# A change to a kernel

A Trainium2 kernel in raw Bass. Each change is traced through the code before it is run; then its result is given, and at the end why.

## The inputs

From the reference program:

~~~python
kernel_name = 'mk_conv_attn_hybrid_d2_conv_nchw128_r2_bd0cf8'
~~~

The reference program's inputs, by name, type and shape:

~~~text
x: float32 [16, 64, 56, 56]
L0_conv_w2: float32 [64, 64, 1, 3]
L0_conv_p6w: float32 [1, 64, 7, 1]
L0_conv_w7: float32 [64, 1, 1, 5]
L0_conv_w8: float32 [64, 1, 5, 5]
L0_conv_p9w: float32 [1, 1, 7, 64]
L1_attn_mask: bool [4, 2048]
L1_attn_wq_w: float32 [1024, 64]
L1_attn_wq_b: float32 [1024]
L1_attn_wk_w: float32 [1024, 64]
L1_attn_wk_b: float32 [1024]
L1_attn_wv_w: float32 [1024, 64]
L1_attn_wv_b: float32 [1024]
L1_attn_dense_w: float32 [64, 1024]
L1_attn_dense_b: float32 [64]
L1_ffn_gate_w: float32 [32, 64]
L1_ffn_gate_b: float32 [32]
L1_ffn_weight1: float32 [32, 65, 256]
L1_ffn_weight2: float32 [32, 257, 64]
~~~

## The kernel

This version passes the check below. Parts that the changes do not touch are left out, as marked.

~~~python
import math
import concourse.bass as bass
from concourse import mybir
from contextlib import ExitStack
F32, F16, BF16 = mybir.dt.float32, mybir.dt.float16, mybir.dt.bfloat16
ALU = mybir.AluOpType
ACT = mybir.ActivationFunctionType
AX = mybir.AxisListType
P = 128
IMAGES, C, H, W = 16, 64, 56, 56
S = H * W
PAIRS = IMAGES // 2
HEADS = 16
FEAT = HEADS * C
NCHUNK = FEAT // P
ROWS = 8
PIX = ROWS * W
NPIX = S // PIX
TILES = (S + P - 1) // P
LAST = S - (TILES - 1) * P
GROUP = 2 * PIX // P
GROUPS = [(g, min(GROUP, TILES - g)) for g in range(0, TILES, GROUP)]
NG = len(GROUPS)
SUB = PIX // 2
COLGROUP = 8
STEPS = 2 * NPIX
# ... lines 27 to 50 left out
HALVES = (slice(0, C), slice(C, P))
# ... lines 52 to 64 left out
LN_EPS, GN_EPS, DEN_EPS = 1e-5, 1e-5, 1e-5
# ... lines 66 to 72 left out
    def __init__(self, sem, per_pair, setup=0, unit=1):
        self.sem, self.per, self.setup, self.unit = sem, per_pair, setup, unit
    def first(self, n):
        return self.sem, n * self.unit
    def at(self, pair, n):
        return self.sem, pair * (self.per * self.unit) + (self.setup + n) * self.unit
    def after(self, n):
        return self.sem, (self.setup + PAIRS * self.per + n) * self.unit
def program(nc, x, w2, p6w, w7, w8, p9w, wq_w, wq_b, wk_w, wk_b, wv_w, wv_b, dense_w, dense_b,
# ... lines 82 to 84 left out
    with ctx:
        ctx.enter_context(nc.allow_non_contiguous_dma(reason="small weights"))
        def sb(name, shape, dtype=F32):
            return ctx.enter_context(nc.sbuf_tensor(name, shape, dtype))
# ... lines 89 to 93 left out
        def g_window(row, col, rows):
            at = 4 + row * PITCH + col
            return G[:, at:at + rows * PITCH].rearrange("p (h w) -> p h w", w=PITCH)[:, :, 0:W]
        T2 = arena[:, S + GSIZE:].rearrange("p (h w) -> p h w", w=PADW2)
        QSIZE = NCHUNK * PIX
        region = sb("region", [P, COLS * P + 2 * S])
        Q = [region[:, i * QSIZE:(i + 1) * QSIZE].rearrange("p (c n) -> p c n", n=PIX) for i in range(3)]
# ... lines 101 to 104 left out
        KT = region[:, QSIZE + 4 * FEAT:QSIZE + 7 * FEAT].rearrange("p (b f) -> p b f", b=3)
        LG = region[0:C, COLS * P:COLS * P + S]
        WT = region[:, COLS * P:COLS * P + TILES * C].rearrange("p (t e) -> p t e", e=C)
        EW = region[0:C, COLS * P + S:COLS * P + 2 * S]
        Y = sb("Y", [P, S])
        un2 = sb("un2", [P, TILES * P])
        UN = {1: un1.rearrange("p (g c) -> p g c", c=C),
              2: un2[:, :].rearrange("p (g c) -> p g c", c=C)}
        UT = {1: un1.rearrange("p (t c) -> p t c", c=P), 2: un2[:, :].rearrange("p (t c) -> p t c", c=P)}
        SQ = sb("SQ", [P, 2 * GROUP, C])
        UHL = sb("UHL", [P, 2 * TILES, 2, C], F16)
        plane = sb("plane", [P, S])
        UTS = [plane[:, i * S // 2:(i + 1) * S // 2].bitcast(F16) for i in range(2)]
        U2 = plane[:, :]
        small = sb("small", [P, S])
        MW = [small[:, i * FEAT:(1 + i) * FEAT].rearrange("p (c o) -> p c o", o=P) for i in range(2)]
        KK = [small[:, 2 * FEAT + i * NCHUNK * STRIP:2 * FEAT + (i + 1) * NCHUNK * STRIP]
              .rearrange("p (c m) -> p c m", m=STRIP) for i in range(2)]
        uhl = UHL[:, :, :, :].rearrange("p g s c -> p (g s c)")
        L2 = uhl.bitcast(F32)[0:C, 0:S]
        PRODUCT = [uhl.bitcast(F32)[:, i * 2 * PIX:(i + 1) * 2 * PIX] for i in range(3)]
        EQ = sb("EQ", [P, 2, 2, PIX])
        WKH, WKL, WQH, WQL = (sb(n, [P, FEAT], F16) for n in ("WKH", "WKL", "WQH", "WQL"))
        BD = sb("BD", [P, HEADS, P + 2])
        D7 = sb("D7", [P, C])
# ... lines 130 to 149 stand in the diff
        W7C = sb("W7C", [P, 5])
        DBC = sb("DBC", [P, 1])
        GBC = sb("GBC", [C, 1])
        EPS = sb("EPS", [P, 1])
        NEG1 = sb("NEG1", [P, 1])
        BS = sb("BS", [P, NPIX, 6])
        MV = sb("MV", [P, 8])
        ST = sb("ST", [P, 2, 4, 2 * GROUP])
        MX = sb("MX", [C, 12])
        ps = {a: ctx.enter_context(nc.psum_tensor(f"ps_{a}", [P, 512 * (2 if a in "ABC" else 1)], F32))
              for a in "ABCDE"}
        turn = [0]
        def misc():
            turn[0] += 1
            return "ABC"[turn[0] % 3]
        def front_uses(first=0):
            return [(("t2", n), misc()) for n in range(first, NPIX)]
        def back_uses(routing):
            uses = [(("ucol", g), misc()) for g in range(len(COLGROUPS))]
            uses += [("t3", "D")]
            uses += [(("wt", g), misc()) for g in range(2)] if routing else []
            uses += [("t3t", misc())] + ([("pool", "E")] if routing else [])
            for g in range(NG):
                uses += [(("conv", g), misc())]
                uses += [(("yt", g - 1), misc())] if g in (1, 2) else []
                uses += [(("uts", i, 0), misc()) for i in range(2)] if g == 2 else []
            return uses
        def pair_uses(last):
# ... lines 178 to 188 left out
            for j in range(ALL_SLOTS):
# ... lines 190 to 193 left out
                uses += [(("dsum", (j - SUM_LAG) // 4), "E")] if slot_of_step(j, SUM_LAG) else []
# ... lines 195 to 202 left out
        final_uses += [(("add", q, n), "ABC"[(q * NPIX + n) % 3]) for q in range(PAIRS) for n in range(NPIX)]
# ... lines 204 to 220 left out
        class Here:
# ... lines 222 to 227 left out
            def area(self, key):
                return ps[order[self.span, key][0]]
# ... lines 230 to 244 left out
            def empty(self, key):
                return emptied_s[order[self.span, key][0]].sem, 1
# ... lines 247 to 250 left out
        def passed(eng):
            eng.sem_inc(waits_passed.sem, 1)
        loaded = signal("loaded", setup=1, unit=16 * 26)
        zeroed = signal("zeroed", setup=1)
        vstep = signal("vstep", per_pair=VLOOP, setup=VSETUP)
# ... lines 256 to 277 left out
        gstep = signal("gstep", 3 * STEPS)
        split_ready = signal("split_ready", STEPS)
# ... lines 280 to 317 left out
        lower, upper = slice(0, C), slice(C, P)
        ew = slice(COLS * P + S, COLS * P + 2 * S)
# ... lines 320 to 327 left out
        def _(sp):
            loads = [(IDN[:], ident_c), (AVG[:], avg_c), (CST[:], cst_c), (CS[:], cs_c)]
# ... lines 330 to 333 left out
            for i in range(2):
                half = slice(i * C, (i + 1) * C)
# ... lines 336 to 351 left out
            def pair_of_images(here):
                pair = here.pair
                for w in here.all_before():
                    sp.wait_ge(*w)
                    passed(sp)
# ... lines 357 to 361 left out
                passed(sp)
# ... lines 363 to 391 left out
            last_load(4)
            for w in end.all_emptied([("eo", 0), ("eo", 1)]):
                sp.wait_ge(*w)
            sp.dma_start(o_keep, EO).then_inc(o_stored.sem, 16)
            sp.wait_ge(*o_stored.after(1))
            sp.wait_ge(*od_zeroed.after(1))
            o_v = o_keep.rearrange("(q i) e o -> i e q o", i=2)
            for first, half in ((0, C), (2, 0), (4, C), (6, 0)):
                for i in range(2):
                    at, qs = half + i * EXPERTS, slice(first, first + 2)
                    sp.dma_start(OD[at:at + EXPERTS, qs, i * C:(i + 1) * C],
                                 o_v[i][:, qs]).then_inc(od_loaded.sem, 16)
            for k in range(PAIRS):
                b, n = last_buffer(k)
                q = LAST_ORDER[k]
                for w in end.all_emptied([("add", k, n) for n in range(NPIX)]):
                    sp.wait_ge(*w)
                sp.dma_start(out_v[q * P:(q + 1) * P, :], LT[b]).then_inc(last_out[b].sem, 16)
                if 2 <= k < PAIRS - BACK + 1:
                    last, turns = last_buffer(k - 1)
                    sp.wait_ge(*last_out[last].after(turns))
                    last_load(k - 1 + BACK)
            for b in range(1 + BACK):
                sp.wait_ge(*last_out[b].after(sum(last_buffer(k)[0] == b for k in range(PAIRS))))
        @block.gpsimd
# ... lines 417 to 423 stand in the diff
            pool.memset(ST[:, :, :, :], 1.0).then_inc(zeroed.sem, 1)
            pool.memset(arena[:, S:], 0.0)
            pool.memset(small[:, 2 * FEAT:], 0.0)
            for u in (region, un2):
                pool.memset(u[:, (TILES - 1) * P:TILES * P], 0.0)
            pool.memset(PT[:, :, :], 1.0).then_inc(zeroed.sem, 1)
            pool.wait_ge(*loaded.first(1))
            def pair_of_images(here):
                pair = here.pair
                for k in range(KTILES):
                    i, t = divmod(k, TILES)
                    if i == 0 and t % GROUP == 0:
                        pool.wait_ge(*un1_ready.at(pair, t // GROUP + 1))
                    if k >= 3:
                        pool.wait_ge(*products_done(k - 3, here))
                    r = tile_rows(t)
                    pool.tensor_tensor(
                        out=UA[0:r, k % 3], op=ALU.mult,
                        in0=UN[1][0:r, 2 * t + i:2 * t + i + 1, :].broadcast_to([r, 2, C]),
                        in1=CS[0:r, t, :].unsqueeze(2).broadcast_to([r, 2, C]),
                    ).then_inc(ua_ready.sem, 1)
                def tap_sum(m):
                    cut = slice(m % POOL_UNITS * 2 * PIX, (m % POOL_UNITS + 1) * 2 * PIX)
                    if m >= POOL_UNITS:
                        pool.wait_ge(*pool_taps.at(pair + 1, m - POOL_UNITS + 1))
                        passed(pool)
                    pool.wait_ge(*product_ready.at(pair + 1, m + 1))
                    pool.tensor_tensor(out=X[:, cut], in0=X[:, cut], in1=PRODUCT[m % 3],
                                       op=ALU.add).then_inc(pool_taps.sem, 1)
                def split(s):
                    pool.wait_ge(*recip_ready.at(pair, s + 1))
                    if s >= 2:
# ... lines 456 to 474 stand in the diff
                    if here.span == "loop" and POOL_LAG <= j < POOL_LAG + POOL_PIECES:
                        tap_sum(j - POOL_LAG)
            with pool.Fori(0, PAIRS - 1) as pair:
                pair_of_images(Here("loop", pair))
            pair_of_images(Here("last", PAIRS - 1))
            pool.wait_ge(*Here("last").emptied("pool"))
            pool.memset(OD, 0.0).then_inc(od_zeroed.sem, 1)
        @block.scalar
        def _(act):
            act.wait_ge(*zeroed.first(1))
            act.wait_ge(*loaded.first(1))
            def group_norm(here):
                act.wait_ge(*here.filled("gvar"))
                act.activation(MV[:, 6:7], here.area("gvar")[:, 0:1], ACT.Sqrt, bias=EPS[:, 0:1])\
                    .then_inc(*here.empty("gvar"))
            def front(here, chunks):
                for n in chunks:
                    key = ("t2", n)
                    act.wait_ge(*here.filled(key))
                    act.activation(T2[:, 3 + n * ROWS:3 + (n + 1) * ROWS, 2:2 + W],
                                   here.area(key)[:, 0:PIX].rearrange("p (h w) -> p h w", w=W),
                                   ACT.Copy).then_inc(*here.empty(key))
            def tokens(here, which, g):
                key, (t, m) = ({1: "yt", 2: "yt2"}[which], g), GROUPS[g]
                act.wait_ge(*here.filled(key))
# ... lines 500 to 504 left out
                ins.then_inc(*here.empty(key))
# ... lines 506 to 515 left out
            def split_tokens(here, g):
                for i in range(2):
# ... lines 518 to 520 left out
                    act.activation(UTS[i][:, t * P:t * P + n], here.area(key)[:, 0:512].bitcast(F16)[:, 0:n],
                                   ACT.Copy).then_inc(*here.empty(key))
            def routing_weights(here):
                for g in range(2):
# ... lines 525 to 531 left out
                    ins.then_inc(*here.empty(key))
            def back(here, pair, routing):
                for g, (j, m) in enumerate(COLGROUPS):
                    key = ("ucol", g)
                    act.wait_ge(*here.filled(key))
                    act.activation(UCOL[0:HALFP, j:j + m, :],
                                   here.area(key)[0:HALFP, 0:m * P].rearrange("p (j c) -> p j c", c=P),
                                   ACT.Copy).then_inc(*here.empty(key))
# ... lines 540 to 563 left out
            def products_out(here, i):
                for b in range(1 + i):
# ... lines 566 to 568 left out
                    act.activation(AT[i][:, b * wide:(b + 1) * wide], here.area(key)[:, 0:wide], ACT.Copy)\
                        .then_inc(*here.empty(key))
            def pair_of_images(here):
# ... lines 572 to 591 left out
                for j in range(ALL_SLOTS):
                    if j < SLOTS:
                        key = ("qp", *divmod(j, 4))
                        act.wait_ge(*here.filled(key))
                        act.activation(EQ[:, j % 2], here.area(key)[:, :]
                                       .rearrange("p (c n) -> p c n", c=2)[:, :, 0:PIX],
# ... lines 598 to 607 left out
                for g, (t, m) in enumerate(GROUPS):
                    key, n = ("u2", g), min(S - t * P, m * P)
                    act.wait_ge(*here.filled(key))
                    act.activation(U2[:, t * P:t * P + n], here.area(key)[:, 0:n], ACT.Copy)\
                        .then_inc(*here.empty(key))
                for n in range(NPIX):
                    key = ("lg", n)
                    act.wait_ge(*here.filled(key))
                    act.activation(LG[:, n * PIX:(n + 1) * PIX], here.area(key)[0:C, 0:PIX], ACT.Identity,
                                   bias=GBC[:, 0:1]).then_inc(*here.empty(key))
# ... lines 618 to 632 left out
            act.activation(HID, end.area("hid")[:, :].rearrange("p (a e b) -> p a e b", a=2, b=IMAGES),
                           ACT.Gelu).then_inc(*end.empty("hid"))
        @block.vector
        def _(dve):
            links = [0]
            now = [vstep.first]
            def link(ins):
                links[0] += 1
                ins.then_inc(vstep.sem, 1)
                dve.wait_ge(*now[0](links[0]))
            for a in "DE":
                dve.sem_inc(emptied_s[a].sem, 1)
            dve.wait_ge(*zeroed.first(1))
            dve.wait_ge(*loaded.first(1))
            for n, one in (("k", 1.0), ("q", 1.0), ("v", 0.0)):
                w = WNAT[n]
                link(dve.tensor_copy(ST[:, 0, 0, 0:NCHUNK], w[:, :, 0, C - 1]))
                link(dve.tensor_tensor(out=w[:, :, 0, :], in0=w[:, :, 0, :], op=ALU.subtract,
                                       in1=ST[:, 0, 0, 0:NCHUNK].unsqueeze(2).broadcast_to([P, NCHUNK, C])))
                link(dve.tensor_scalar(w[:, :, 0, C - 1], WB[n], one, None, ALU.add))
                dve.tensor_copy(w[:, :, 1, :], w[:, :, 0, :]).then_inc(prepared.sem, 1)
            for k in range(3):
                for i in range(2):
                    half = slice(i * C, (i + 1) * C)
                    link(dve.tensor_copy(W2B[half, k, i, :], W2N[half, :, k]))
            dve.tensor_copy(IDH[:, :], IDN[:, :]).then_inc(prepared.sem, 1)
            link(dve.tensor_scalar(P9T[:, :, :], P9N, CORR_SCALE, None, ALU.mult))
            for half in HALVES:
                link(dve.tensor_scalar(D7[half, :], IDN[half, half], W7C[half, 2:3], None, ALU.mult))
                link(dve.tensor_tensor(
                    out=DIAG[half], op=ALU.mult,
                    in0=IDN[half, half].unsqueeze(1).broadcast_to([C, DIAGONALS, C]),
# ... lines 665 to 678 stand in the diff
            link(dve.tensor_copy(BD[:, :, P], IDN[:, C - 1:C].broadcast_to([P, HEADS])))
            link(dve.tensor_copy(BD[:, :, P + 1], IDN[:, P - 1:P].broadcast_to([P, HEADS])))
            start = Here("setup")
            for n, hi, lo in (("wk", WKH, WKL), ("wq", WQH, WQL)):
                dve.wait_ge(*start.filled(n))
                link(dve.tensor_copy(hi[:, :], start.area(n)[:, :]))
                dve.tensor_tensor(out=lo[:, :], in0=start.area(n)[:, :], in1=hi[:, :], op=ALU.subtract)\
                    .then_inc(*start.empty(n))
            dve.wait_ge(*start.filled("wd"))
            dve.tensor_copy(WDT, start.area("wd")[:, 0:NCHUNK * C].rearrange("p (c o) -> p c o", o=C))\
                .then_inc(*start.empty("wd"))
            dve.wait_ge(*start.filled("vd"))
            for s in range(2):
                vd = start.area("vd")[:, s * 512:(s + 1) * 512].rearrange("p (h j r) -> p h j r", h=8, r=TURN)
                for j in range(STRIPS):
                    at = j * STRIP
                    link(dve.tensor_copy(BD[0:C, s:HEADS:2, at:at + TURN], vd[0:C, :, j]))
                    ins = dve.tensor_copy(BD[C:P, s:HEADS:2, at + TURN:at + STRIP], vd[C:P, :, j])
            ins.then_inc(*start.empty("vd"))
            dve.wait_ge(*start.filled("w2"))
            dve.tensor_copy(W2T[:, :, :], start.area("w2")[:, 0:3 * P].rearrange("p (k o) -> p k o", k=3))\
                .then_inc(*start.empty("w2"))
            dve.wait_ge(*start.filled("gw"))
            dve.tensor_copy(GWT[:, :], start.area("gw")[:, 0:C]).then_inc(*start.empty("gw"))
            dve.wait_ge(*zeroed.first(2))
            def group_norm(pair, n):
                if n == 0:
                    dve.wait_ge(*x_loaded.at(pair, 1))
                dve.bn_stats(out=BS[:, n, :], in_=X[:, n * PIX:(n + 1) * PIX]).then_inc(stats.sem, 1)
                if n == NPIX - 1:
                    dve.wait_ge(*stats.at(pair, NPIX))
                    passed(dve)
                    dve.bn_aggr(out=MV[:, 0:2], in_=BS[:, :, :]).then_inc(gn_mean.sem, 1)
            def group_norm_variance(here):
                dve.wait_ge(*here.filled("gmean"))
                link(dve.tensor_copy(MV[:, 2:3], here.area("gmean")[:, 0:1]))
                link(dve.tensor_tensor(out=MV[:, 3:4], in0=MV[:, 0:1], in1=MV[:, 2:3], op=ALU.subtract))
                link(dve.tensor_tensor(out=MV[:, 4:5], in0=MV[:, 3:4], in1=MV[:, 3:4], op=ALU.mult))
                dve.tensor_tensor(out=MV[:, 5:6], in0=MV[:, 4:5], in1=MV[:, 1:2], op=ALU.add)\
                    .then_inc(*here.empty("gmean"))
            def group_norm_apply(here):
                dve.wait_ge(*here.emptied("gvar"))
                link(dve.reciprocal(MV[:, 7:8], MV[:, 6:7]))
                dve.tensor_scalar(g_window(4, 0, H), X.rearrange("p (h w) -> p h w", w=W),
                                  MV[:, 2:3], MV[:, 7:8], ALU.subtract, ALU.mult).then_inc(g_ready.sem, 1)
            piece = [0]
            def depthwise(here, pair, count, limit=PIECES):
                first = here.span == "setup"
                end = min(piece[0] + count, FIRST_PIECES if first else limit)
                for m in range(piece[0], end):
# ... lines 729 to 745 left out
                    rows = min(2 * ROWS, H - row)
                    if which == 8:
                        window, w = g_window(row + 2 * (k // 5), 2 * (k % 5) - 4, rows), W8C
                    else:
                        window, w = T2[:, row + 3:row + rows + 3, k:k + W], W7C
# ... lines 751 to 753 left out
                    chunk = X[:, row * W:(row + rows) * W].rearrange("p (h w) -> p h w", w=W)
                    dve.scalar_tensor_tensor(out=chunk, in0=window, scalar=w[:, k:k + 1], in1=chunk,
                                             op0=ALU.mult, op1=ALU.add).then_inc(taps_done.sem, 1)
                piece[0] = end
            def taps(here):
                dve.wait_ge(*here.filled("t3"))
                t3 = here.area("t3")[:, 0:4 * C].rearrange("p (i c) -> p i c", i=4)
                link(dve.tensor_copy(OS[:, 0, 0:3 * C], here.area("t3")[:, C:4 * C]))
                for i in range(4):
                    k = 3 - i
                    ins = dve.scalar_tensor_tensor(out=L10[:, k, :], in0=t3[:, i, :], scalar=P6[:, k:k + 1],
                                                   in1=P9T[:, k, :], op0=ALU.mult, op1=ALU.mult)
                link(ins)
                dve.tensor_tensor(out=L10[:, 3, :], in0=L10[:, 3, :], in1=D7[:, :], op=ALU.add)\
                    .then_inc(*here.empty("t3"))
                dve.wait_ge(*here.filled("t3t"))
                for i in range(1, 4):
                    k = 3 + i
                    ins = dve.scalar_tensor_tensor(
                        out=L10[:, k, :], in0=here.area("t3t")[:, (i - 1) * C:i * C], scalar=P6[:, k:k + 1],
                        in1=P9T[:, k, :], op0=ALU.mult, op1=ALU.mult)
                ins.then_inc(*here.empty("t3t"))
            def conv_residual(here, pair, g):
                key, (parts, rows) = ("conv", g), CONV_PARTS[g]
# ... lines 778 to 781 left out
                for b, row in enumerate(parts):
                    cut = slice(row * W, (row + rows) * W)
                    for i in range(2):
                        ins = dve.tensor_tensor(
                            out=Y[HALVES[i], cut], in0=here.area(key)[HALVES[i ^ b], i * 512:i * 512 + rows * W],
                            in1=X[HALVES[i], cut], op=ALU.add)
                ins.then_inc(*here.empty(key))
            def norm_part(here, which, sums, g, part):
# ... lines 790 to 792 left out
                if part == 0:
                    dve.wait_ge(*here.emptied(({1: "yt", 2: "yt2"}[which], g)))
                    link(dve.tensor_reduce(out=st[:, 0], in_=u, axis=AX.X, op=ALU.add))
                    link(dve.tensor_scalar(st[:, 3], st[:, 0], 1.0 / C, None, ALU.mult))
                elif part == 1:
                    link(dve.tensor_tensor(out=u, in0=u, in1=st[:, 3].unsqueeze(2).broadcast_to([P, 2 * m, C]),
                                           op=ALU.subtract))
                elif part == 2:
                    link(dve.tensor_tensor(out=SQ[:, 0:2 * m, :], in0=u, in1=u, op=ALU.mult))
                else:
                    dve.tensor_reduce(out=st[:, 1], in_=SQ[:, 0:2 * m, :], axis=AX.X, op=ALU.add)\
# ... lines 804 to 807 left out
            def norm_scale(which, std, pair, g):
# ... lines 809 to 812 left out
                link(dve.reciprocal(st[:, 3], st[:, 2]))
                return dve.tensor_tensor(out=u, in0=u, op=ALU.mult,
                                         in1=st[:, 3].unsqueeze(2).broadcast_to([P, 2 * m, C]))
            def norm1_scale(pair, g):
                t, m = GROUPS[g]
                link(norm_scale(1, ln1_std, pair, g))
# ... lines 819 to 825 left out
            def routing(here):
                for w in here.all_emptied([("lg", n) for n in range(NPIX)]):
                    dve.wait_ge(*w)
                passed(dve)
                if here.span == "loop":
                    dve.wait_ge(*pool_taps.at(here.pair + 1, POOL_PIECES))
                    passed(dve)
                link(dve.max(out=MX[:, 0:8], in_=LG))
                dve.tensor_scalar(MX[:, 8:9], MX[:, 0:1], -1.0, None, ALU.mult).then_inc(lmax_ready.sem, 1)
                dve.match_replace(out=L2, in_to_replace=MX[:, 0:8], in_values=LG, imm_value=LOW)\
                    .then_inc(l2_ready.sem, 1)
            def shares(here):
                dve.wait_ge(*exp_ready.at(here.pair, 2))
                link(dve.tensor_tensor(out=EW, in0=EW, in1=L2, op=ALU.subtract))
                link(dve.reciprocal(MX[:, 10:11], MX[:, 9:10]))
                dve.tensor_scalar(EW, EW, MX[:, 10:11], None, ALU.mult).then_inc(w_ready.sem, 1)
            def pooled(here):
# ... lines 843 to 847 left out
                ins.then_inc(*here.empty("pool"))
# ... lines 849 to 869 left out
            def k_features(here, k):
# ... lines 871 to 875 left out
                    dve.wait_ge(*products_done(k - 3, here))
                dve.scalar_tensor_tensor(out=KT[0:r, k % 3], in0=E[0:r, k % 2], scalar=1.0,
                                         in1=here.area(key)[0:r, :], op0=ALU.min, op1=ALU.max)\
                    .then_inc(*here.empty(key))
            def head_matrices(here, i):
                for g in range(2):
                    key = ("m", i, g)
                    dve.wait_ge(*here.filled(key))
                    m = here.area(key)[:, :].rearrange("p (c n) -> p c n", n=256)
                    dve.tensor_copy(MW[i][:, 4 * g:4 * g + 4, :], m[:, :, 0:P])
                    for hh in range(2):
                        for cs in range(2):
                            half = slice(hh * C, (hh + 1) * C)
                            ins = dve.tensor_copy(KK[i][half, 4 * g:4 * g + 4, cs * TURN + 2 * g + hh],
                                                  m[half, :, P + cs])
                    ins.then_inc(*here.empty(key))
            def q_features(here, s, cc):
                n, key = 4 * s + cc, ("qp", s, cc)
                dve.wait_ge(*eq_ready.at(here.pair, n + 1))
                if s >= 3:
                    dve.wait_ge(*(here.filled(("out", s - 3)) if cc == 3
                                  else q_used.at(here.pair, 3 * (s - 3) + cc + 1)))
                dve.scalar_tensor_tensor(
                    out=Q[s % 3][:, 2 * cc:2 * cc + 2, :], in0=EQ[:, cc % 2], scalar=1.0,
                    in1=here.area(key)[:, :].rearrange("p (c n) -> p c n", c=2)[:, :, 0:PIX],
                    op0=ALU.min, op1=ALU.max).then_inc(*here.empty(key))
            def q_scale(here, s, cc):
                key = ("rb", s, cc)
                q = Q[s % 3][:, 2 * cc:2 * cc + 2, :]
                dve.wait_ge(*here.filled(key))
                dve.tensor_tensor(out=q, in0=q, op=ALU.mult,
                                  in1=here.area(key)[:, :].rearrange("p (c n) -> p c n", c=2)[:, :, 0:PIX])\
                    .then_inc(*here.empty(key))
            def den_parts(here, s):
                n = s // 2
                dve.wait_ge(*here.filled(("den", s)))
                dve.tensor_tensor(out=DS[:, :], in0=here.area(("den", s))[:, 0:PIX],
                                  in1=CST[:, n * PIX:(n + 1) * PIX], op=ALU.mult)\
# ... lines 914 to 920 stand in the diff
                if s >= 1:
                    dve.wait_ge(*split_ready.at(here.pair, s))
                dve.reciprocal(RR[:, 1], RR[:, 0]).then_inc(recip_ready.sem, 1)
            def out_parts(here, s):
                n = s // 2
                dve.wait_ge(*here.filled(("out", s)))
                dve.tensor_tensor(out=OS[:, s % 2], in0=here.area(("out", s))[:, 0:PIX],
                                  in1=CST[:, n * PIX:(n + 1) * PIX], op=ALU.mult)\
                    .then_inc(*here.empty(("out", s)))
            def out_residual(here, n):
                cut = slice(n * PIX, (n + 1) * PIX)
                dve.wait_ge(*here.filled(("fold", n)))
                dve.scalar_tensor_tensor(out=Y[:, cut], in0=here.area(("fold", n))[:, 0:PIX],
                                         scalar=DBC[:, 0:1], in1=Y[:, cut], op0=ALU.add, op1=ALU.add)\
                    .then_inc(*here.empty(("fold", n)))
            def pair_of_images(here):
                pair = here.pair
                conv = here.span == "loop"
                for k in range(KTILES):
                    k_features(here, k)
                    for g in (2, 3):
                        if 0 <= k - SUM_TILES[g] < 4:
                            norm_part(here, 1, ln1_sums, g, k - SUM_TILES[g])
                    if k in SCALE_TILES:
                        norm1_scale(pair, SCALE_TILES.index(k))
                    if k in SPLIT_TILES:
# ... lines 947 to 995 left out
            assert links[0] == VSETUP, links[0]
# ... lines 997 to 1006 left out
            for g in range(2):
                dve.wait_ge(*end.filled(("eo", g)))
                dve.tensor_copy(EO[:, 16 * g:16 * g + 16, :],
                                end.area(("eo", g))[0:IMAGES, :].rearrange("p (e o) -> p e o", o=C))\
                    .then_inc(*end.empty(("eo", g)))
            for k in range(PAIRS):
# ... lines 1013 to 1015 left out
                for n in range(NPIX):
                    key, cut = ("add", k, n), slice(n * PIX, (n + 1) * PIX)
                    dve.wait_ge(*end.filled(key))
                    dve.tensor_tensor(out=LT[b][:, cut], in0=end.area(key)[:, 0:PIX], in1=LT[b][:, cut],
                                      op=ALU.add).then_inc(*end.empty(key))
        @block.tensor
        def _(pe):
# ... lines 1023 to 1025 left out
            for m, (n, w) in enumerate((("wk", "k"), ("wq", "q"))):
                pe.wait_ge(*prepared.first(m + 1))
                for c in range(NCHUNK):
                    ins = pe.transpose(start.area(n)[:, c * P:(c + 1) * P],
                                       WNAT[w][:, c].rearrange("p s d -> p (s d)"), IDN[:, :])
                ins.then_inc(*start.fill(n))
            for c in range(NCHUNK):
                ins = pe.transpose(start.area("wd")[:, c * C:(c + 1) * C], DN[:, c * P:(c + 1) * P], IDN[0:C, 0:C])
# ... lines 1034 to 1037 left out
            for h in range(HEADS):
                c, half = h // 2, slice(h % 2 * C, (h % 2 + 1) * C)
# ... lines 1040 to 1045 left out
            for k in range(3):
                ins = pe.transpose(start.area("w2")[:, k * P:(k + 1) * P],
                                   W2B[:, k].rearrange("p s i -> p (s i)"), IDN[:, :])
            ins.then_inc(*start.fill("w2"))
            pe.wait_ge(*start.room("gw"))
            pe.transpose(start.area("gw")[:, 0:C], GWB, IDN[0:C, 0:C]).then_inc(*start.fill("gw"))
# ... lines 1052 to 1058 left out
            def front(here, pair, chunks):
                for n in chunks:
# ... lines 1061 to 1064 left out
                    for k in range(3):
                        ins = pe.matmul(here.area(key)[:, 0:PIX], W2T[:, k, :],
                                        g_window(4 + n * ROWS, k - 1, ROWS), start=k == 0, stop=k == 2)
                    ins.then_inc(*here.fill(key))
            def correlations(here):
                for g, (j, m) in enumerate(COLGROUPS):
                    key = ("ucol", g)
                    pe.wait_ge(*here.room(key))
                    for a in range(m):
                        at = 4 + 4 * PITCH + j + a
                        ins = pe.transpose(here.area(key)[0:HALFP, a * P:(a + 1) * P],
                                           G[:, at:at + (HALFP - 1) * SPLIT + 1:SPLIT], IDN[:, :])
# ... lines 1077 to 1080 left out
                for j in range(SPLIT):
                    for half in HALVES:
# ... lines 1083 to 1085 left out
            def turned_correlations(here):
                pe.wait_ge(*here.emptied("t3"))
                pe.wait_ge(*here.room("t3t"))
                passed(pe)
                for i in range(3):
                    for half in HALVES:
                        ins = pe.matmul(here.area("t3t")[half, i * C:(i + 1) * C], OS[half, 0, i * C:(i + 1) * C],
                                        IDN[half, half], start=True, stop=True)
                ins.then_inc(*here.fill("t3t"))
            def conv(here, g):
                key, (parts, rows) = ("conv", g), CONV_PARTS[g]
                pe.wait_ge(*here.room(key))
                passed(pe)
                first = here.span == "setup"
                def quarters(weights, window, start, stop):
                    for b, row in enumerate(parts):
                        for i in range(2):
                            ins = pe.matmul(here.area(key)[HALVES[i ^ b], i * 512:i * 512 + rows * W],
                                            weights[HALVES[i]], window(row)[HALVES[i]], start=start, stop=stop)
                    return ins
                for j in range(DIAGONALS if first else 0):
                    k = 25 - DIAGONALS + j
                    quarters(DIAG[:, j, :], lambda row: g_window(row + 2 * (k // 5), 2 * (k % 5) - 4, rows),
                             j == 0, False)
                if g == 0:
                    pe.wait_ge(*here.emptied("t3t"))
                    passed(pe)
                    for w in here.all_emptied([("t2", m) for m in range(NPIX)]):
                        pe.wait_ge(*w)
                    passed(pe)
                for k in range(7):
                    ins = quarters(L10[:, k, :], lambda row: T2[:, row + k:row + k + rows, 2:2 + W],
                                   k == 0 and not first, k == 6)
                ins.then_inc(*here.fill(key))
            def to_tokens(here, which, g):
                key, (t, m) = ({1: "yt", 2: "yt2"}[which], g), GROUPS[g]
                pe.wait_ge(*here.room(key))
                passed(pe)
                for a in range(m):
                    r, at = tile_rows(t + a), (t + a) * P
                    ins = pe.transpose(here.area(key)[0:r, a * P:(a + 1) * P], Y[:, at:at + r], IDN[:, :])
                ins.then_inc(*here.fill(key))
            def split_tokens(here, pair, g):
                pe.wait_ge(*u_split.at(pair, g + 1))
                for i in range(2):
                    key, (t, m) = ("uts", i, g), GROUPS[g]
                    pe.wait_ge(*here.room(key))
                    passed(pe)
# ... lines 1134 to 1139 left out
            def routing_weights(here):
                pe.wait_ge(*w_ready.at(here.pair, 1))
                for g in range(2):
                    key = ("wt", g)
                    pe.wait_ge(*here.room(key))
                    passed(pe)
                    for t in range(16 * g, min(16 * g + 16, TILES)):
                        r = tile_rows(t)
                        ins = pe.transpose(here.area(key)[0:r, t % 16 * C:(t % 16 + 1) * C],
                                           EW[:, t * P:t * P + r], IDN[0:C, 0:C])
# ... lines 1150 to 1159 left out
            def back(here, pair, routing):
# ... lines 1161 to 1166 left out
                for g in range(NG):
                    conv(here, g)
                    if g in (1, 2):
                        for w in here.all_emptied([("conv", m) for m in range(g)]):
                            pe.wait_ge(*w)
                        passed(pe)
# ... lines 1173 to 1175 left out
            def k_project(here, k):
# ... lines 1177 to 1182 left out
                for n in range(2):
                    cut = slice(n * 512, (n + 1) * 512)
# ... lines 1185 to 1206 left out
            def head_matrices(here, i):
                for b in range(1 + i):
                    pe.wait_ge(*here.emptied(("kv", i, b)))
                for g in range(2):
                    key = ("m", i, g)
                    pe.wait_ge(*here.room(key))
                    for h in range(8 * g, 8 * g + 8):
                        c = h // 2 % 4
                        half = slice(h % 2 * C, (h % 2 + 1) * C)
# ... lines 1216 to 1218 left out
            def q_project(here, s, cc):
                n, i = divmod(s, 2)
                key = ("qp", s, cc)
                pe.wait_ge(*here.room(key))
                for a in range(2):
                    c = 2 * cc + a
                    for m, w in enumerate((WQH, WQL)):
                        ins = pe.matmul(here.area(key)[:, a * 512:a * 512 + PIX], w[:, c * P:(c + 1) * P],
                                        UTS[i][:, n * PIX:(n + 1) * PIX], start=m == 0, stop=m == 1)
                ins.then_inc(*here.fill(key))
            def q_denominators(here, s, g):
                key, i = ("den", s), s % 2
                if g == 0:
                    pe.wait_ge(*here.room(key))
                    if s < 2:
                        for w in here.all_emptied([("m", i, 0), ("m", i, 1)]):
                            pe.wait_ge(*w)
                        passed(pe)
                for w in here.all_emptied([("qp", s, 2 * g), ("qp", s, 2 * g + 1)]):
                    pe.wait_ge(*w)
                for j in range(STRIPS):
                    c = STRIPS * g + j
                    ins = pe.matmul(here.area(key)[j * STRIP:(j + 1) * STRIP, 0:PIX], KK[i][:, c, :],
                                    Q[s % 3][:, c, :], start=g == 0, stop=g == 1)
                if g == 1:
                    ins.then_inc(*here.fill(key))
            def q_sums(here, s):
# ... lines 1246 to 1267 stand in the diff
                if cc == 0:
                    pe.wait_ge(*here.room(key))
                pe.wait_ge(*here.emptied(("rb", s, cc)))
                for c in (2 * cc, 2 * cc + 1):
                    ins = pe.matmul(here.area(key)[:, 0:PIX], MW[i][:, c, :], Q[s % 3][:, c, :],
                                    start=c == 0, stop=c == NCHUNK - 1)
                if cc == 3:
                    ins.then_inc(*here.fill(key))
                else:
                    ins.then_inc(q_used.sem, 1)
            def q_fold(here, n):
                key = ("fold", n)
                pe.wait_ge(*here.emptied(("out", 2 * n + 1)))
                pe.wait_ge(*here.room(key))
                for i in range(2):
                    ins = pe.matmul(here.area(key)[i * C:(i + 1) * C, 0:PIX], FOLD[:, :], OS[:, i],
                                    start=True, stop=True)
                ins.then_inc(*here.fill(key))
            def pair_of_images(here):
                pair = here.pair
                for w in here.all_before():
                    pe.wait_ge(*w)
                for k in range(KTILES + 2):
                    if k < KTILES:
                        k_project(here, k)
# ... lines 1293 to 1324 left out
                for g, (t, m) in enumerate(GROUPS):
# ... lines 1326 to 1328 left out
                    passed(pe)
                    for a in range(m):
                        r = tile_rows(t + a)
                        ins = pe.transpose(here.area(key)[:, a * P:a * P + r], UT[2][0:r, t + a, :],
                                           IDN[0:r, 0:r])
# ... lines 1334 to 1336 left out
                for n in range(NPIX):
                    key = ("lg", n)
                    pe.wait_ge(*here.room(key))
                    pe.matmul(here.area(key)[0:C, 0:PIX], GWT[:, :], U2[:, n * PIX:(n + 1) * PIX],
# ... lines 1341 to 1358 left out
                for a in range(2):
                    col = (a * EXPERTS + e) * IMAGES
                    ins = pe.matmul(end.area("hid")[:, col:col + IMAGES], W1S[:, e, a * P:(a + 1) * P],
                                    PT[:, e, :], start=True, stop=True)
            ins.then_inc(*end.fill("hid"))
            pe.wait_ge(*end.emptied("hid"))
            pe.wait_ge(*ones_ready.after(1))
            pe.wait_ge(*w2_loaded.after(1))
            for g in range(2):
                key = ("eo", g)
                pe.wait_ge(*end.room(key))
                for e in range(16 * g, 16 * g + 16):
                    dst = end.area(key)[0:IMAGES, e % 16 * C:(e % 16 + 1) * C]
                    for a in range(2):
                        pe.matmul(dst, HID[:, a, e, :], W2S[:, a, e, :], start=a == 0, stop=False)
                    ins = pe.matmul(dst, ONES, B2S[:, e, :], start=False, stop=True)
                ins.then_inc(*end.fill(key))
            pe.wait_ge(*od_loaded.after(1))
            for k in range(PAIRS):
                b = last_buffer(k)[0]
                for due in LDUE[k]:
                    source, turns = last_buffer(due)
                    pe.wait_ge(*last_w[source - 1].after(turns))
                for n in range(NPIX):
                    key = ("add", k, n)
                    pe.wait_ge(*end.room(key))
# ... lines 1385 to 1391 stand in the diff
        "L1_attn_wq_b", "L1_attn_wk_w", "L1_attn_wk_b", "L1_attn_wv_w", "L1_attn_wv_b", "L1_attn_dense_w",
        "L1_attn_dense_b", "L1_ffn_gate_w", "L1_ffn_gate_b", "L1_ffn_weight1", "L1_ffn_weight2"]
def shape_constants():
    import numpy as np
    ident = np.eye(P, dtype=np.float32)
    channel = np.arange(P)
    avg = np.where(channel[:, None] // 2 == channel[None, :] // 2, 0.5, 0.0).astype(np.float32)
    pos = (np.float32(1.57) * np.arange(S, dtype=np.float32) / np.float32(S)).astype(np.float32)
    cos, sin = np.cos(pos).astype(np.float32), np.sin(pos).astype(np.float32)
    turn = np.arange(P)[:, None] % STRIP < TURN
    cst = np.where(turn, cos[None, :], sin[None, :]).astype(np.float32)
    padded = np.zeros((2, TILES * P), np.float32)
    padded[0, :S], padded[1, :S] = cos, sin
    cs = np.ascontiguousarray(padded.reshape(2, TILES, P).transpose(2, 1, 0))
    return {"ident": ident, "avg": avg, "cst": cst, "cs": cs}
def kernel(**inputs):
    import numpy as np
    import concourse.bacc as bacc
    from concourse.bass_utils import run_bass_kernel_spmd
    nc = bacc.Bacc("TRN2", target_bir_lowering=False, num_devices=1,
                   dynamic_dma_scratch_size=2048)
    arrays, args = {}, []
    for name in _INS:
        arrays[name] = np.ascontiguousarray(inputs[name])
    arrays.update(shape_constants())
# ... lines 1417 to 1425 left out
~~~

## The check

Each version is built for the chip and then run in the instruction-level simulator with its race detector on. The run must end, and the outputs must be finite and agree with the reference within bounds. A version can fail by a data race, a semaphore race, a deadlock, NaN or inf, wrong values, a read of memory that it has not written, or a refusal by the build. The simulator fills memory that was never written with NaN and refuses most reads of bytes that still belong to an earlier tile.

## Change 1, to the kernel above

~~~diff
--- before.py
+++ after.py
@@ -130,20 +130,22 @@
         W2T = sb("W2T", [P, 3, P])
         P9T = sb("P9T", [P, 7, C])
         L10 = sb("L10", [P, 7, C])
-        SELB = sb("SELB", [96, 2, HEADS, C], BF16)
+        SELB = sb("SELB", [P, HEADS, C], BF16)
         CST = sb("CST", [P, S])
         CS = sb("CS", [P, TILES, 2])
         IDN = sb("IDN", [P, P])
         IDH = sb("IDH", [P, P], F16)
         AVG = sb("AVG", [P, P])
-        SEL = sb("SEL", [P, 2, 3, 2, HEADS])
+        SEL = sb("SEL", [P, C])
+        MASK = sb("MASK", [P, 2])
+        HEADROW = sb("HEADROW", [P, HEADS])
         FOLD = sb("FOLD", [P, C])
         GWT = sb("GWT", [P, C])
         UA = sb("UA", [P, 3, 2, C])
         DS = sb("DS", [P, PIX])
         OS = sb("OS", [P, 2, PIX])
-        RR = sb("RR", [96, 3, SUB])
-        RS3 = sb("RS3", [96, 2, SUB], BF16)
+        RR = sb("RR", [P, 3, SUB])
+        RS3 = sb("RS3", [P, 2, SUB], BF16)
         PT = sb("PT", [C + 1, EXPERTS, IMAGES])
         P6 = sb("P6", [P, 7])
         W8C = sb("W8C", [P, 25])
@@ -417,7 +419,7 @@
         def _(pool):
             pool.memset(W2B, 0.0)
             pool.memset(GWB, 0.0)
-            pool.memset(SEL[:, :, :, :, :], 0.0)
+            pool.memset(SEL[:, :], 0.0)
             pool.memset(EPS[:, :], GN_EPS)
             pool.memset(NEG1[:, :], -1.0)
             pool.memset(BD[:, :, :], 0.0)
@@ -456,19 +458,16 @@
                         pool.wait_ge(*here.filled(("rb", s - 2, 3)))
                     passed(pool)
                     parts = RS3[:, s % 2]
-                    pool.tensor_copy(parts, RR[:, 1]).then_inc(gstep.sem, 1)
+                    pool.tensor_scalar(parts, RR[:, 1], MASK[:, 0:1], None, ALU.mult).then_inc(gstep.sem, 1)
                     pool.wait_ge(*gstep.at(pair, 3 * s + 1))
                     pool.tensor_tensor(out=RR[:, 2], in0=RR[:, 1], in1=parts,
                                        op=ALU.subtract).then_inc(gstep.sem, 1)
                     pool.wait_ge(*gstep.at(pair, 3 * s + 2))
                     passed(pool)
-                    pool.tensor_copy(parts[32:64], RR[32:64, 2])
-                    pool.tensor_copy(parts[64:96], RR[64:96, 2]).then_inc(gstep.sem, 1)
+                    pool.tensor_scalar(parts, RR[:, 2], MASK[:, 1:2], None, ALU.mult).then_inc(gstep.sem, 1)
                     pool.wait_ge(*gstep.at(pair, 3 * s + 3))
-                    pool.tensor_tensor(out=parts[64:96], in0=RR[64:96, 2], in1=parts[64:96],
+                    pool.tensor_tensor(out=parts, in0=RR[:, 2], in1=parts,
                                        op=ALU.subtract).then_inc(split_ready.sem, 1)
-                    pool.wait_ge(*split_ready.at(pair, s + 1))
-                    passed(pool)
                 for j in range(SLOTS + POOL_LAG):
                     if slot_of_step(j, RECIP_LAG + 1):
                         split((j - RECIP_LAG - 1) // 4)
@@ -665,14 +664,16 @@
                     in1=W8C[half, 25 - DIAGONALS:].unsqueeze(2).broadcast_to([C, DIAGONALS, C])))
             rows_of_heads = IDN[:, :].rearrange("p (c a g h) -> p a g c h", a=2, g=TURN // 2, h=2)
             for m in range(3):
-                rows = slice(32 * m, 32 * m + 32)
-                for j in range(2):
-                    at = 32 * m + HEADS * j
-                    link(dve.tensor_copy(SELB[rows, j], IDN[rows, at:at + HEADS].unsqueeze(2)
-                                         .broadcast_to([32, HEADS, C])))
-                    link(dve.tensor_tensor(out=SEL[:, j, m, j, :].rearrange("p (g c h) -> p g c h", g=2, h=2),
-                                           in0=rows_of_heads[:, 0, 0:2], in1=rows_of_heads[:, 1, 0:2],
-                                           op=ALU.add))
+                link(dve.tensor_tensor(out=SEL[:, m * HEADS:(m + 1) * HEADS]
+                                       .rearrange("p (g c h) -> p g c h", g=2, h=2),
+                                       in0=rows_of_heads[:, 0, 0:2], in1=rows_of_heads[:, 1, 0:2],
+                                       op=ALU.add))
+            parts_of_rows = IDN[:, :].rearrange("p (j m h) -> p h j m", j=2, m=4)
+            link(dve.tensor_reduce(out=HEADROW[:, :], in_=parts_of_rows[:, :, :, 0:3], axis=AX.XY, op=ALU.add))
+            link(dve.tensor_copy(SELB[:, :, :], HEADROW[:, :].unsqueeze(2).broadcast_to([P, HEADS, C])))
+            for m in range(2):
+                rows = IDN[:, :].rearrange("p (j r) -> p j r", j=2)[:, :, (m + 1) * HEADS:3 * HEADS]
+                link(dve.tensor_reduce(out=MASK[:, m:m + 1], in_=rows, axis=AX.XY, op=ALU.add))
             turns = IDN[:, :].rearrange("p (j a r) -> p j a r", a=2, r=TURN)
             link(dve.tensor_tensor(out=FOLD[:, :].rearrange("p (j r) -> p j r", r=TURN),
                                    in0=turns[:, :, 0], in1=turns[:, :, 1], op=ALU.add))
@@ -914,7 +915,7 @@
                     .then_inc(*here.empty(("den", s)))
             def den_guard(here, s):
                 dve.wait_ge(*here.filled(("dsum", s)))
-                dve.tensor_scalar(RR[:, 0], here.area(("dsum", s))[0:96, 0:SUB], DEN_EPS, None, ALU.add)\
+                dve.tensor_scalar(RR[:, 0], here.area(("dsum", s))[:, 0:SUB], DEN_EPS, None, ALU.add)\
                     .then_inc(*here.empty(("dsum", s)))
             def den_reciprocal(here, s):
                 dve.wait_ge(*here.emptied(("dsum", s)))
@@ -1246,22 +1247,21 @@
                 key = ("dsum", s)
                 pe.wait_ge(*here.emptied(("den", s)))
                 pe.wait_ge(*here.room(key))
+                passed(pe)
                 for j in range(2):
-                    ins = pe.matmul(here.area(key)[0:96, 0:SUB],
-                                    SEL[:, j].rearrange("p m d h -> p (m d h)"),
-                                    DS[:, j * SUB:(j + 1) * SUB], start=j == 0, stop=j == 1)
+                    ins = pe.matmul(here.area(key)[HALVES[j], 0:SUB], SEL[:, :],
+                                    DS[:, j * SUB:(j + 1) * SUB], start=True, stop=True)
                 ins.then_inc(*here.fill(key))
             def q_broadcast(here, s, cc):
                 key = ("rb", s, cc)
                 pe.wait_ge(*split_ready.at(here.pair, s + 1))
                 pe.wait_ge(*here.room(key))
-                for a in range(2):
-                    c = 2 * cc + a
-                    for j in range(2):
-                        at = a * 512 + j * SUB
-                        ins = pe.matmul(here.area(key)[:, at:at + SUB],
-                                        SELB[:, j, 2 * c:2 * c + 2, :].rearrange("p h c -> p (h c)"),
-                                        RS3[:, s % 2], start=True, stop=True)
+                passed(pe)
+                for a, j in ((0, 0), (1, 1), (1, 0), (0, 1)):
+                    c, at = 2 * cc + a, a * 512 + j * SUB
+                    ins = pe.matmul(here.area(key)[:, at:at + SUB],
+                                    SELB[HALVES[j], 2 * c:2 * c + 2, :].rearrange("p h c -> p (h c)"),
+                                    RS3[HALVES[j], s % 2], start=True, stop=True)
                 ins.then_inc(*here.fill(key))
             def q_output(here, s, cc):
                 key, i = ("out", s), s % 2
@@ -1385,7 +1385,7 @@
                     pe.matmul(end.area(key)[:, 0:PIX], OD[:, LAST_ORDER[k], :],
                               LFULL[b][:, n * PIX:(n + 1) * PIX], start=True, stop=True)\
                         .then_inc(*end.fill(key))
-VSETUP = 63
+VSETUP = 58
 VLOOP = 53
 LOW = -3.0e38
 _INS = ["x", "L0_conv_w2", "L0_conv_p6w", "L0_conv_w7", "L0_conv_w8", "L0_conv_p9w", "L1_attn_wq_w",
~~~

### Trace

1. Hunks in order.
 - Allocation: SELB becomes [P, 16, 64] bf16, SEL [P, 64], RR and RS3 get 128 rows, and MASK [P, 2] and HEADROW [P, 16] are new.
 - Pool setup: the SEL memset changes shape.
 - Pool `split`: MASK multiplies replace the copies on rows 32:64 and 64:96. The closing wait on `split_ready` goes.
 - DVE setup: SEL, HEADROW, SELB and MASK are built.
 - `den_guard`: reads 128 rows.
 - `q_sums`: two matmuls go to partition halves of one bank, plus `passed(pe)`.
 - `q_broadcast`: K=64 matmuls on row halves, in the order (0,0),(1,1),(1,0),(0,1), plus `passed(pe)`.
 - VSETUP goes from 63 to 58.

2. Space. SELB falls from 4096 to 2048 bytes per partition and SEL from 768 to 256. MASK adds 8 and HEADROW 64. RR and RS3 keep their bytes per partition. The total shrinks, so no space question arises.

3. VSETUP. The old loop made 3 × 2 × 2 = 12 links. The new code makes 3 for SEL, 1 for HEADROW, 1 for SELB and 2 for MASK, 7 in all. 63 − 12 + 7 = 58, so `assert links[0] == VSETUP` holds.

4. SEL contents. Each m writes 16 columns, so columns 0:48 hold three copies of the head selector and 48:64 keep zero from `pool.memset(SEL[:, :], 0.0)`. That memset precedes the `zeroed` increments, and DVE waits `zeroed.first(1)` before writing. The column order (g c h) gives 8g + 2c + h, the head number. A matmul with lhsT [128, 64] gives 64 output rows, which fits `HALVES[j]`.

5. HEADROW and MASK contents. The view `(j m h)` has 2 × 4 × 16 = 128 columns. Reducing j and m in 0:3 gives, for row 64j + 16m + h, a one at head h, and zero when m = 3. MASK column 0 takes columns 16:48 of each 64, so it is one for m = 1, 2. Column 1 takes 32:48, so it is one for m = 2. The outputs are fp32, the inputs are IDN, and each is linked before its next use.

6. The split by row class.
 - m = 0: parts 0, RR2 = r, parts 0, final bf16(r).
 - m = 1: parts bf16(r), RR2 = r − hi, parts 0, final bf16(r − hi).
 - m = 2: parts hi, RR2 = r − hi, parts mid, final the remainder after mid.
 - m = 3: the sum is 0, so RR0 = 1e-5, the reciprocal is about 1e5 and finite. SELB is zero there.
 The three parts sum to r, as wanted. No NaN or wrong value arises.

7. Who orders MASK before Pool reads it? `split` begins with `pool.wait_ge(*recip_ready.at(pair, s + 1))`. DVE raises that only after the setup links, each of which waited for completion. The read is ordered. The input, output and pointer scalar are all in SBUF and start at partition 0, so Pool touches no PSUM.

8. Does the removed self-wait expose RR[:, 2] or RS3? The last op of split s reads RR2 while split s+1 rewrites RR2. Split s+1 needs `recip_ready`, and `den_reciprocal` for s+1 waits `split_ready.at(here.pair, s)` with its own s, here the completion of split s. For s = 0, 1, 2 up to 13 the chain holds. Across pairs, split 13 is consumed by PE in `q_broadcast`, then by DVE in `q_scale`, before the next pair's reciprocal 0. RS3 alternates, and its reuse waits `here.filled(("rb", s - 2, 3))`. The same chain orders successive `split_ready` increments. `gstep` still receives three increments per split, matching `3 * s + 1` to `3 * s + 3`.

9. `q_sums`. j = 0 writes rows 0:64, j = 1 rows 64:128, both columns 0:224 of bank E. Both have start=True. Does the second clear the first's bits? The Trainium skill's PSUM page gives the zero region as the bank times the quadrants written; these are quadrants 0-1 and 2-3. Both use all 128 contraction rows, so they are only different column tiles, which may share a bank. `den_guard` then reads 128 rows, all written.

10. `q_broadcast`, shapes. lhsT is [64, 128] and rhs [64, 224], both starting at partition 0 or 64, so the operands agree. The output is 128 partitions. at is 0, 736, 512, 224 for the four matmuls, and each range stays inside its 512-word bank: 736 + 224 = 960 and 224 + 224 = 448. `q_scale` reads 0:448 and 512:960, all written.

11. `q_broadcast`, banks and row tiles.
 - (0,0): lower bank, rows 0:64.
 - (1,1): upper bank, rows 64:128.
 - (1,0): upper bank, rows 0:64.
 - (0,1): lower bank, rows 64:128.
 Matmuls 1 and 2 use different row tiles and different banks, which is permitted. Matmuls 2 and 3 write one bank, the same four quadrants, from different row tiles. Does anything order them? Between them stands no wait: the only waits are `split_ready` and `here.room(key)`, in front of the loop, and only the last matmul increments.

12. Is queue order enough? The Trainium skill's PSUM page says different row tiles cannot access the same bank at the same time, that software must synchronise them, and that doing so raises a collision or gives silently wrong sums. Its TensorE page says matmuls on distinct row groups run concurrently with starts about 4 ns apart, and complete in program order. Completion order does not exclude overlap. Matmul 3 needs row tile 0, freed when matmul 1 ends; matmul 2 started just after matmul 1 and is still ending then. Disjoint columns (736:960 and 512:736) do not help, since the clash is by bank and quadrant.

13. Does the kernel elsewhere keep the rule? `conv` writes `[HALVES[i ^ b], i * 512:...]` with `weights[HALVES[i]]`, so each bank belongs to one row tile. `turned_correlations` uses one bank but output partitions equal to the row half, so the quadrants differ. The new loop is the only printed place where two row tiles write one bank and quadrant without a wait. The full-row matmuls it replaces (96 rows, all from partition 0) had no such pair.

14. Semaphores. The extra `passed(pe)` raises `waits_passed`, on which no printed line waits. The declaration is left out, so nothing further is claimed from it.

15. Weighing. Values, counts, space and the Pool chain all close. The remaining fault is the unordered pair in `q_broadcast`, met at the first s = 0, cc = 0: (1,1) against (1,0) in the upper bank, and possibly (0,0) against (0,1). The doubt is whether the detector judges row tiles of one engine. If it does, the first failure is a PSUM bank conflict. If it does not, the version passes. The forecast is a data race, with considerable room for a pass.

Verdict before the run: it fails with a data race (chance of passing: 44 in 100).

### Result

The version failed with a data race.

~~~text
PsumBankConflict: PSUM bank conflict (core 0): PE WRITE(ps_C) and the earlier PE WRITE(ps_C) both use PSUM bank 5, partitions 0-31, and nothing orders them: the earlier instruction is PE instruction #873 and engine PE is only synchronized with PE instructions through #859. PSUM collision: two Tensor Engine matmuls from different row tiles (stationary operands at SBUF partitions 64 and 0, tiling mode 64x128) write the same PSUM bank quadrant (partitions 0-127 and 0-127) without ordering. The PE array runs different row tiles of one tiling mode concurrently; on trn2 this is NRT error 1004 (PSUM_COLLISION) at 4 or more fp32 columns per matmul and silently wrong sums at 1-2 columns.
Prior Instruction I-7044 :  PE Matmult out=[dt.float32@ps_C_set+736:[[1024, 128], [1, 224]]] in=[dt.bfloat16@RS3_set+28672:[[448, 64], [1, 224]], dt.bfloat16@SELB_set+65664:[[1024, 64], [1, 128]]] start_tensor_calc=True stop_tensor_calc=True tile_size=(64, 128) tile_position=(64, 0) 
Current Instruction I-7045 :  PE Matmult out=[dt.float32@ps_C_set+512:[[1024, 128], [1, 224]]] in=[dt.bfloat16@RS3_set:[[448, 64], [1, 224]], dt.bfloat16@SELB_set+128:[[1024, 64], [1, 128]]] start_tensor_calc=True stop_tensor_calc=True tile_size=(64, 128) tile_position=(0, 0) 
~~~

## Trying a fix

Steps 11 and 12 found this fault. Instruction I-7044 is (1,1), row tile (64, 0), at `ps_C` column 736; I-7045 is (1,0), row tile (0, 0), at column 512. A repair must bind each bank to one row tile, so `j` has to choose the bank, in `q_scale` too.

~~~diff
--- before.py
+++ after.py
@@ -903,8 +903,9 @@
             def q_scale(here, s, cc):
                 key = ("rb", s, cc)
-                q = Q[s % 3][:, 2 * cc:2 * cc + 2, :]
+                q = Q[s % 3][:, 2 * cc:2 * cc + 2, :].rearrange("p a (j u) -> p a j u", j=2)
                 dve.wait_ge(*here.filled(key))
                 dve.tensor_tensor(out=q, in0=q, op=ALU.mult,
-                                  in1=here.area(key)[:, :].rearrange("p (c n) -> p c n", c=2)[:, :, 0:PIX])\
+                                  in1=here.area(key)[:, :].rearrange("p (j n) -> p j n", j=2)[:, :, 0:PIX]
+                                  .rearrange("p j (a u) -> p a j u", a=2))\
                     .then_inc(*here.empty(key))
             def den_parts(here, s):
@@ -1259,5 +1260,5 @@
                 passed(pe)
                 for a, j in ((0, 0), (1, 1), (1, 0), (0, 1)):
-                    c, at = 2 * cc + a, a * 512 + j * SUB
+                    c, at = 2 * cc + a, j * 512 + a * SUB
                     ins = pe.matmul(here.area(key)[:, at:at + SUB],
                                     SELB[HALVES[j], 2 * c:2 * c + 2, :].rearrange("p h c -> p (h c)"),
~~~

Offsets become 0, 736, 224 and 512, so the lower bank takes only rows 0:64 and the upper only rows 64:128. Reuse of an area still waits on `here.room(key)`. `q_scale` reads the same 896 columns in the order a, j, u, which matches `q`. No count or space changes. The risk is the permuted view with three free dimensions, a shape the setup code already uses, or a later fault that this one hid. Chance of passing: 88 in 100.

The patched version passed the check.

The run confirms that giving each row tile its own bank removes the conflict, and that `q_scale` reads the products back in matching order, since the outputs agreed; the patched version was not run on a chip. The patch cures the fault with no added wait and keeps the K=64 split. The sentence before the patch that a repair must bind each bank to one row tile is too strict: a wait on a semaphore that the earlier row tile's matmul raises on completion would order the pair as well. The loop order stays, and its part was not tested alone. No other printed place needs the same repair.

## Why change 1 failed

The deciding rule is in the Trainium skill's PSUM page: different row tiles may not write one bank and quadrant at once, and software must order them. Before the change every matmul here contracted the same 96 rows from partition 0, so a single row tile wrote both banks and queue order was enough.

A chip would be harmed: both the skill page and the message give error 1004 at 4 or more columns, and these matmuls have 224.

The trace in hindsight. The forecast of a data race was right, though it left 44 in 100 for a pass. Steps 11 and 12 decided it: they named (1,1) against (1,0) in the upper bank and found no wait between them. Step 8, in its claim that split 13 is consumed before the next pair's first reciprocal, rests partly on left-out lines of the pair body. The result settles the doubt of step 15: the checker does judge row tiles of one engine. The other pair, (0,0) against (0,1) in the lower bank, is not named by the message and was not run on its own; the patched version puts those two in different banks.

To carry over. When a full-row matmul is split into row halves, compute for each matmul its stationary start partition and its output bank and quadrants. Two row tiles of one tiling mode that write one bank and quadrant need an ordering wait or an explicit drain between them, or separate banks or quadrants, even when their columns are disjoint.
